# A change to a kernel

A Trainium2 kernel in raw Bass. Each change is traced through the code before it is run; then its result is given, and at the end why.

## The inputs

The reference program's inputs, by name, type and shape:

~~~text
L0_attn_hidden_states: float32 [8, 512, 256]
L0_attn_Wq: float32 [256, 384]
L0_attn_Wk: float32 [256, 384]
L0_attn_Wv: float32 [256, 384]
L0_attn_Wa: float32 [256, 6]
L0_attn_Wb: float32 [256, 6]
L0_attn_Wg: float32 [256, 384]
L0_attn_Wo: float32 [384, 256]
L0_attn_conv_q: float32 [384, 4]
L0_attn_conv_k: float32 [384, 4]
L0_attn_conv_v: float32 [384, 4]
L0_attn_rms_w: float32 [64]
L0_ffn_centroids: float32 [16, 256]
L0_ffn_gate_bias: float32 [16]
L0_ffn_wg_s: float32 [256, 256]
L0_ffn_wu_s: float32 [256, 256]
L0_ffn_wd_s: float32 [256, 256]
L0_ffn_wg: float32 [16, 256, 128]
L0_ffn_wu: float32 [16, 256, 128]
L0_ffn_wd: float32 [16, 128, 256]
L1_attn_W_K: float32 [16, 128, 256]
L1_attn_W_Q: float32 [16, 128, 256]
L1_attn_W_V: float32 [16, 128, 256]
L1_attn_W_O: float32 [256, 2048]
L1_ffn_lut: float32 [16]
L1_ffn_gate_idx: int32 [688, 256]
L1_ffn_up_idx: int32 [688, 256]
L1_ffn_down_idx: int32 [256, 688]
~~~

## The kernel

This version passes the check below. Parts that the changes do not touch are left out, as marked.

~~~python
from contextlib import ExitStack
import math
import numpy as np
import concourse.bass as bass
from concourse import mybir
ALU = mybir.AluOpType
ACT = mybir.ActivationFunctionType
F32 = mybir.dt.float32
F32R = mybir.dt.float32r
BF16 = mybir.dt.bfloat16
I32 = mybir.dt.int32
AX_X = mybir.AxisListType.X
P = 128
NB, T, D = 8, 512, 256
NT = T // P
KD = D // P
HEADS0, PAIRS = 6, 32
HALF = HEADS0 * PAIRS // 2
TAPS = 4
EPS = 1e-5
NEXP, NSHARED = 16, 2
# ... lines 22 to 27 stand in the diff
INTER_PAD = -(-INTER // P) * P
NM = INTER_PAD // P
LUTN = 16
FW = KD * INTER_PAD * 2 + NM * D
LC = FW // NB
# ... lines 33 to 36 left out
PI_MAX = 3.1415925
RSQRT_SEED = float(0x5F3759DF)
START = 1
# ... lines 40 to 53 stand in the diff
        causal = sb("causal", [P, P], BF16)
        half_pi = sb("half_pi", [P, 1])
        fws = sb("fws", [P, FW])
        xin = sb("xin", [P, NT, D])
        xr = sb("xr", [P, NT, D])
        xn = sb("xn", [P, NT, D])
# ... lines 60 to 96 left out
        mask = sb1("mask", [P, NT, NE])
        sg = [sb1(f"sg{i}", [P, T]) for i in range(2)]
        act = [sb1(f"act{i}", [P, T]) for i in range(2)]
        stage1.close()
        def split(name, shape):
# ... lines 102 to 113 stand in the diff
        negmax = sb("negmax", [P, NT])
        rsum = sb("rsum", [P, NT])
        rinv = sb("rinv", [P, NT])
        fsg = [sb(f"fsg{i}", [P, T]) for i in range(2)]
        ft = [sb(f"ft{i}", [P, T]) for i in range(2)]
        fa2 = split("fa2", [P, NM, T])
        def ffn_weights(part):
            w = fw2[part]
            return (w[:, 0:KD * INTER_PAD].rearrange("p (k n) -> p k n", k=KD),
                    w[:, KD * INTER_PAD:2 * KD * INTER_PAD].rearrange("p (k n) -> p k n", k=KD),
                    w[:, 2 * KD * INTER_PAD:].rearrange("p (m n) -> p m n", m=NM))
        s_const = sem("consts_loaded")
        s_made = sem("consts_made")
# ... lines 127 to 132 stand in the diff
        s_x1free = sem("x_taken_stage2")
        s_st1 = sem("x1_stored")
        s_st2 = sem("out_stored")
        s_kept1 = sem("residual_stored_stage1")
        s_xn = [sem(f"ln{n}_normalised") for n in range(4)]
        s_hTp = [sem(f"ln{n}_transposed") for n in range(4)]
        s_hTa = [sem(f"ln{n}_copied_by_scalar") for n in range(4)]
        s_hTv = [sem(f"ln{n}_copied_by_vector") for n in range(4)]
        s_lnc = [sem(f"ln{n}_chain") for n in range(4)]
        s_xdone = [sem(f"sublayer{n}_added") for n in range(4)]
# ... lines 143 to 167 left out
        s_up = sem("expert_up_product")
        s_silu = sem("expert_silu")
        s_act = sem("expert_activation")
        s_dn = sem("expert_down_product")
# ... lines 172 to 184 stand in the diff
        s_kl = sem("k_split")
        s_vh = sem("v_high")
        s_vl = sem("v_split")
# ... lines 188 to 196 left out
        s_o = sem("out_product_bank")
        s_ob = sem("out_product_added")
# ... lines 199 to 201 left out
        s_fg = sem("ffn_gate_product")
        s_fu = sem("ffn_up_product")
# ... lines 204 to 210 left out
        def rows(ap):
            return ap.rearrange("(n p) d -> p n d", p=P)
# ... lines 213 to 219 left out
        def prob_at(j):
            return ((0, 0), (1, 0), (2, 0), (1, 3 * P))[j]
        @block.sync
        def _(sp):
            for dst, src in ((w0s, w0), (wabs, wab), (cws, cw), (invfs, invf), (rmsws, rmsw), (wo0s, wo0),
# ... lines 225 to 230 stand in the diff
                sp.wait_ge(s_up, b * NE + START)
                for p in range(2):
                    sp.dma_start(wgu[p][:], wexp[p][:, 0:2 * D]).then_inc(s_w[p], 16)
                sp.wait_ge(s_dn, b * NE + START)
                for p in range(2):
                    sp.dma_start(wdn[p][:], wexp[p][:, 2 * D:]).then_inc(s_wd[p], 16)
                with sp.Fori(1, NE // 2) as i:
                    for p in range(2):
                        w = wexp[bass.ds(2 * i + p, 1), :, :].rearrange("a p n -> (a p) n")
                        sp.wait_ge(s_up, b * NE + 2 * i + p - 1 + START)
                        sp.dma_start(wgu[p][:], w[:, 0:2 * D]).then_inc(s_w[p], 16)
# ... lines 242 to 255 stand in the diff
                pool.sem_inc(s, START)
            pool.memset(ident[:], 0.0).then_inc(s_made, 1)
            pool.memset(ident_bf[:], 0.0).then_inc(s_made, 1)
# ... lines 259 to 271 left out
                               pattern=[[PAIRS, 3]], channel_multiplier=-1).then_inc(s_made2, 1)
            with pool.Fori(0, NB) as b:
                pool.wait_ge(s_acc, (b + 1) * NE + START)
# ... lines 275 to 300 stand in the diff
            sc.wait_ge(s_made2, 5)
            def layer_norm_copy(n, b):
                sc.wait_ge(s_hTp[n], b + 1)
                sc.activation(hT[:, 0, :], bank[0][:], ACT.Copy).then_inc(s_hTa[n], 1)
            with sc.Fori(0, NB) as b:
                layer_norm_copy(0, b)
                for hf in range(2):
                    for j, dst in enumerate((al, be, ge, go)):
                        sc.wait_ge(s_pa, b * 8 + hf * 4 + j + 1)
                        if j < 2:
                            sc.activation(dst[:, hf, :], bank[4 + j][0:HALF, :], ACT.Tanh, scale=0.5).then_inc(s_ga, 1)
                        else:
                            sc.activation(dst[:, hf, :], bank[4 + j][0:HALF, :], ACT.Silu).then_inc(s_ga, 1)
# ... lines 314 to 329 left out
                sc.activation(aff[:], bia[:], ACT.Exp, scale=-1.0).then_inc(s_ex, 1)
                for e in (0, 1):
                    sc.wait_ge(s_gu, b * NE + e + 1)
                    sc.activation(sg[e][:], bank[e][:], ACT.Silu).then_inc(s_silu, 1)
                with sc.Fori(2, NE, 2) as e:
                    for p in range(2):
                        sc.wait_ge(s_gu, b * NE + e + (p + 1))
                        sc.wait_ge(s_act, b * NE + e + (p - 1))
# ... lines 338 to 365 stand in the diff
                        for i in tiles:
                            ins = sc.activation(pr[:, i, 0:(i + 1) * P], score(i), ACT.Exp, bias=negmax[:, i:i + 1],
                                                accum_out=rsum[:, i:i + 1])
                    ins.then_inc(s_e, 1)
                def high_probs(g):
                    for n in range(3):
                        sc.wait_ge(s_t, 3 * g + n + 1)
                        high(p2[0][:, n, 0:PROB_COLS[n]], bank[2 + n][:, 0:PROB_COLS[n]], s_ph)
# ... lines 374 to 406 stand in the diff
                        sc.wait_ge(s_fm, b * NM + m - 1)
                    sc.activation(fsg[m % 2][:], bank[m % 2][:], ACT.Silu).then_inc(s_fs, 1)
                silu(0)
                for m in range(NM):
                    if m + 1 < NM:
# ... lines 412 to 424 stand in the diff
            v.memset(fws[:], 0.0)
            for k in range(KD):
                for j in range(2):
# ... lines 428 to 439 left out
            def layer_norm(n, b, src):
                done = [0]
                def link(ins):
                    done[0] += 1
                    ins.then_inc(s_lnc[n], 1)
                    v.wait_ge(s_lnc[n], b * LN_LINKS + done[0])
                for i in range(NT):
                    ins = v.bn_stats(stats[:, i, :], src[:, i, :])
                link(ins)
                v.tensor_tensor(mv[:, :, 0], stats[:, :, 1], stats[:, :, 4], ALU.add)
                v.tensor_tensor(rt[:, 0:NT], stats[:, :, 1], stats[:, :, 4], ALU.subtract)
                link(v.tensor_tensor(mv[:, :, 1], stats[:, :, 2], stats[:, :, 5], ALU.add))
                v.tensor_scalar(mv[:, :, 0], mv[:, :, 0], 0.5, None, ALU.mult)
                v.tensor_scalar(mv[:, :, 1], mv[:, :, 1], 1.0 / D, EPS, ALU.mult, ALU.add)
                link(v.tensor_tensor(rt[:, 0:NT], rt[:, 0:NT], rt[:, 0:NT], ALU.mult))
# ... lines 455 to 460 stand in the diff
                ins.then_inc(s_xn[n], 1)
# ... lines 462 to 471 stand in the diff
                    v.tensor_tensor(at(parts[1]), src, high_, ALU.subtract).then_inc(done, 1)
                else:
                    v.scalar_tensor_tensor(at(parts[1]), src, scale, high_, ALU.mult, ALU.subtract).then_inc(done, 1)
            with v.Fori(0, NB) as b:
                v.wait_ge(s_x0, (b + 1) * 16)
                layer_norm(0, b, xin)
                done = [0]
                def link(ins):
                    done[0] += 1
                    ins.then_inc(s_l0, 1)
                    v.wait_ge(s_l0, b * L0_LINKS + done[0])
                def conv_tile(n, dst, hf, quant, first):
                    v.wait_ge(s_pv, b * 8 + n + 1)
                    src = bank[n % 4][0:HALF, :]
# ... lines 486 to 498 left out
                for hf in range(2):
                    conv_tile(4 * hf + 0, ang, hf, 0, True)
                    conv_tile(4 * hf + 1, ang, hf, 1, False)
                    a, n_ = ang[:, hf, :], turns[:, hf, :]
# ... lines 503 to 509 left out
                for hf in range(2):
# ... lines 511 to 522 left out
                    v.tensor_tensor_scan(oo[h], al[h], t3[h], 0.0, ALU.mult, ALU.add).then_inc(s_scan, 1)
# ... lines 524 to 543 left out
                v.wait_ge(s_kept1, b + START)
# ... lines 545 to 547 left out
                ins.then_inc(s_x0free, 1)
                v.wait_ge(s_x0free, b + 1 + START)
# ... lines 550 to 562 left out
                for turn in range(2):
# ... lines 564 to 569 left out
                    dst = pick if turn == 0 else r2
# ... lines 571 to 585 left out
                def activate(g, p):
                    v.wait_ge(s_silu, g + 1)
                    v.wait_ge(s_up, g + 1 + START)
                    v.tensor_tensor(act[p][:], sg[p][:], bank[2 + p][:], ALU.mult).then_inc(s_act, 1)
                def accumulate(g, e, p):
                    v.wait_ge(s_dn, g + 1 + START)
                    v.wait_ge(s_acc, g + START)
# ... lines 593 to 595 left out
                    ins.then_inc(s_acc, 1)
                def lut_step(g, e):
                    v.tensor_scalar(ftmp[:], fidxs[:, bass.ds(b * LC, LC)], lutks[:, bass.ds(e, 1)],
                                    luts[:, bass.ds(e, 1)], ALU.is_equal, ALU.mult).then_inc(s_lut, 1)
                    v.wait_ge(s_lut, 2 * g + 1 + START)
                    v.tensor_tensor(fws[:, bass.ds(b * LC, LC)], fws[:, bass.ds(b * LC, LC)], ftmp[:],
                                    ALU.add).then_inc(s_lut, 1)
                activate(b * NE, 0)
                with v.Fori(0, NE - 2, 2) as e:
                    for p in range(2):
                        g = b * NE + e + p
                        v.wait_ge(s_lut, 2 * g + START)
# ... lines 608 to 610 left out
                activate(b * NE + NE - 1, 1)
                accumulate(b * NE + NE - 2, NE - 2, 0)
                accumulate(b * NE + NE - 1, NE - 1, 1)
# ... lines 614 to 636 stand in the diff
                        for i in tiles:
                            ins = v.tensor_reduce(negmax[:, i:i + 1], score(i), AX_X, ALU.max, negate=True)
                        ins.then_inc(s_mx, 1)
                def low_probs(g):
                    for n in range(3):
                        v.wait_ge(s_ph, 3 * g + n + 1)
                        low(p2, bank[2 + n][:, 0:PROB_COLS[n]], s_pl, lambda part: part[:, n, 0:PROB_COLS[n]])
                def low_z(g):
                    v.wait_ge(s_zh, g + 1)
                    low(z2, bank[0][:], s_zl)
                def invert_sums(g):
                    v.wait_ge(s_ob, g + START)
# ... lines 649 to 654 stand in the diff
                        for i in (2 * n, 2 * n + 1):
# ... lines 656 to 663 stand in the diff
                    if not last:
# ... lines 665 to 683 stand in the diff
                    if m >= 2:
                        v.wait_ge(s_fa, b * NM + m - 1)
                    v.tensor_tensor(ft[m % 2][:], fsg[m % 2][:], bank[2 + m % 2][:], ALU.mult).then_inc(s_fm, 1)
                def ffn_low(m):
                    v.wait_ge(s_fh, b * NM + m + 1)
                    low(fa2, ft[m % 2][:], s_fa, lambda part: part[:, m, :])
# ... lines 690 to 692 left out
                        ffn_product(m + 1)
                    ffn_low(m)
# ... lines 695 to 715 stand in the diff
            def project(dst, w):
                for k in range(KD):
                    ins = mm(dst, w(k), hT[:, k, :], start=(k == 0), stop=(k == KD - 1))
                return ins
            with pe.Fori(0, NB) as b:
                layer_norm_transpose(0, b)
                for hf in range(2):
# ... lines 723 to 728 left out
                    for kind, j, w in plan:
                        if hf == 1:
                            pe.wait_ge(s_cv if kind == "v" else s_ga, b * 8 + j + 1)
                        dst = bank[j if kind == "v" else 4 + j][0:HALF, :]
                        project(dst, w).then_inc(s_pv if kind == "v" else s_pa, 1)
                pe.wait_ge(s_cv, b * 8 + 8)
                for hf in range(2):
                    pe.wait_ge(s_sq, b * 2 + hf + 1)
                    for i in range(NT):
                        dst = bank[2][:, i * HEADS0 + 3 * hf:i * HEADS0 + 3 * hf + 3]
# ... lines 739 to 749 left out
                for i in range(NT):
                    dst = bank[6 + i // 2][:, (i % 2) * D:(i % 2 + 1) * D]
# ... lines 752 to 764 left out
                def gate_up(g, p, nload):
                    pe.wait_ge(s_w[p], nload * 16)
# ... lines 767 to 769 left out
                    project(bank[2 + p][:], lambda k: wgu[p][:, D + k * P:D + (k + 1) * P]).then_inc(s_up, 1)
                def gate_up_first(g, p, nload):
                    pe.wait_ge(s_w[p], nload * 16)
                    pe.wait_ge(s_lgc, b + 1)
                    project(bank[p][:], lambda k: wgu[p][:, k * P:(k + 1) * P]).then_inc(s_gu, 1)
                    project(bank[2 + p][:], lambda k: wgu[p][:, D + k * P:D + (k + 1) * P]).then_inc(s_up, 1)
                def down(g, p, nload):
                    pe.wait_ge(s_wd[p], nload * 16)
# ... lines 778 to 781 left out
                    ins.then_inc(s_dn, 1)
# ... lines 783 to 785 left out
                with pe.Fori(0, NE // 2 - 1) as i:
                    for p in (1, 0):
                        g = b * NE + 2 * i + (2 - p)
                        gate_up(g + 1, 1 - p, b * (NE // 2) + i + 2)
                        pe.wait_ge(s_acc, g - 1 + START)
                        down(g, p, b * (NE // 2) + i + (1 if p else 2))
                pe.wait_ge(s_acc, b * NE + NE - 2 + START)
                down(b * NE + NE - 1, 1, b * (NE // 2) + NE // 2)
            def mm3(dst, w, x, start, stop):
                mm(dst, w[0], x[0], start=start, stop=False)
                mm(dst, w[0], x[1], start=False, stop=False)
# ... lines 797 to 819 stand in the diff
                    for tiles in SCORE_BANKS:
                        for i in tiles:
                            dst = score(i)
                            mm3(dst, parts(q2, lambda t: t[:, i * P:(i + 1) * P]),
                                parts(k2, lambda t: t[:, 0:(i + 1) * P]), True, False)
                            ins = mm(dst[:, i * P:(i + 1) * P], ident_bf[:], causal[:], start=False, stop=True)
                        ins.then_inc(s_s, 1)
                def transpose_probs(g):
                    pe.wait_ge(s_e, g + 1)
                    for tiles in PROB_TILES:
                        for j in tiles:
                            n, c = prob_at(j)
                            for i in range(j, NT):
# ... lines 833 to 896 stand in the diff
_OUT = (NB, T, D)
def kernel(**inputs):
    import concourse.bacc as bacc
    from concourse.bass_utils import run_bass_kernel_spmd
    a = {k: np.asarray(v) for k, v in inputs.items()}
# ... lines 902 to 905 left out
    wq, wk, wv, wg = (a["L0_attn_W" + c] for c in "qkvg")
    w0 = np.stack([halves(wq, 0), halves(wk, 0), halves(wv, 0), halves(wv, 1), halves(wg, 0), halves(wg, 1)], 1)
    w0 = kt(w0.reshape(D, -1)).reshape(P, KD, 6, 2, HALF)
    wab = kt(np.concatenate([a["L0_attn_Wa"], a["L0_attn_Wb"]], 1)).reshape(P, KD, 2, HEADS0)
    cq, ck, cv = (a["L0_attn_conv_" + c].T for c in "qkv")
    cw = np.stack([halves(cq, 0), halves(ck, 0), halves(cv, 0), halves(cv, 1)])
    cw = cw.transpose(3, 0, 2, 1)
    invf = np.tile((1.0 / 10000.0 ** (np.arange(0, 64, 2, dtype=np.float32) / np.float32(64))).astype(np.float32), 3)
    rw = np.tile(a["L0_attn_rms_w"].reshape(PAIRS, 2), (3, 1))
    wo0 = a["L0_attn_Wo"].reshape(2, HALF, 2, D).transpose(1, 0, 2, 3)
    cent = kt(a["L0_ffn_centroids"].T)
    gb = np.tile(a["L0_ffn_gate_bias"], (P, NT, 1))
    gate = np.concatenate([a["L0_ffn_wg"], a["L0_ffn_wg_s"].reshape(D, NSHARED, P).transpose(1, 0, 2)])
    up = np.concatenate([a["L0_ffn_wu"], a["L0_ffn_wu_s"].reshape(D, NSHARED, P).transpose(1, 0, 2)])
    down = np.concatenate([a["L0_ffn_wd"], a["L0_ffn_wd_s"].reshape(NSHARED, P, D)])
    def ekt(w):
        return w.reshape(NE, KD, P, P).transpose(0, 2, 1, 3).reshape(NE, P, D)
# ... lines 923 to 931 stand in the diff
    fidx = np.concatenate([kt(padded(gi).T).reshape(P, -1), kt(padded(ui).T).reshape(P, -1),
                           padded(di.T).reshape(NM, P, D).transpose(1, 0, 2).reshape(P, -1)], 1)
# ... lines 934 to 940 stand in the diff
        arr = np.ascontiguousarray(arr)
        arrays[f"in_{name}"] = arr
        args.append(nc.dram_tensor(f"in_{name}", arr.shape, mybir.dt.from_np(arr.dtype), kind="ExternalInput").ap())
    args.append(nc.dram_tensor("out_x", _OUT, F32, kind="ExternalOutput").ap())
    two_layer_program(nc, *args)
    r = run_bass_kernel_spmd(nc, [arrays], core_ids=[0])
    return r.results[0]["out_x"]
~~~

## The check

Each version is built for the chip and then run in the instruction-level simulator with its race detector on. The run must end, and the outputs must be finite and agree with the reference within bounds. A version can fail by a data race, a semaphore race, a deadlock, NaN or inf, wrong values, a read of memory that it has not written, or a refusal by the build. The simulator fills memory that was never written with NaN and refuses most reads of bytes that still belong to an earlier tile.

## Change 1, to the kernel above

~~~diff
--- before.py
+++ after.py
@@ -22,6 +22,8 @@
 NE = NEXP + NSHARED
 SHARED_RATIO = 0.1
 NH, DH = 16, 128
+NPAIR = NH // 2
+QUADS = NH // 4 - 1
 SCALE = 1.0 / math.sqrt(DH)
 NEG = -1e10
 INTER = 688
@@ -40,14 +42,14 @@
 LN_LINKS = 14
 L0_LINKS = 50
 RC_LINKS = 19
-def two_layer_program(nc, x_in, w0, wab, cw, invf, rmsw, wo0, cent, gbias, wexp, iota16, lutk, wqkvo, fidx, lut, out):
+def two_layer_program(nc, x_in, w0, wab, cw, invf, rmsw, wo0, cent, gbias, wexp, iota16, lutk, wpair, fidx, lut, out):
     ctx = ExitStack()
     with ctx:
         def sb(name, shape, dt=F32):
             return ctx.enter_context(nc.sbuf_tensor(name, shape, dt))
         def sem(name):
             return ctx.enter_context(nc.semaphore(name))
-        x1 = nc.dram_tensor("x1_between_stages", [NB, T, D], F32, kind="Internal").ap()
+        x1 = nc.dram_tensor("x1_between_stages", [NB + 1, T, D], F32, kind="Internal").ap()
         bank = [ctx.enter_context(nc.psum_tensor(f"bank{i}", [P, 512], F32)) for i in range(8)]
         ident = sb("ident", [P, P])
         ident_bf = sb("ident_bf", [P, P], BF16)
@@ -102,12 +104,15 @@
             return [sb(f"{name}_{part}", shape, F32R) for part in ("high", "low")]
         fw2 = split("fw2", [P, FW])
         h2 = split("h2", [P, KD, T])
-        wraw = [sb(f"wraw{i}", [P, 4 * D]) for i in range(2)]
-        wqkv2 = [split(f"wqkv{i}", [P, 3, KD, DH]) for i in range(2)]
+        f2 = split("f2", [P, KD, T])
+        wraw = [sb(f"wraw{i}", [P, 6 * D]) for i in range(2)]
+        wraw_o = [sb(f"wraw_o{i}", [P, 2, D]) for i in range(2)]
+        wqk2 = [split(f"wqk{i}", [P, 2, KD, DH]) for i in range(2)]
+        wv2 = [split(f"wv{i}", [P, KD, 2 * DH]) for i in range(2)]
         wo2 = [split(f"wo{i}", [P, D]) for i in range(2)]
         q2 = split("q2", [P, T])
         k2 = split("k2", [P, T])
-        v2 = [split(f"v2{i}", [P, NT, DH]) for i in range(2)]
+        v2 = [split(f"v2{i}", [P, NT, 2, DH]) for i in range(2)]
         pr = sb("pr", [P, NT, T])
         p2 = split("p2", [P, 3, T])
         z2 = split("z2", [P, T])
@@ -127,6 +132,7 @@
         s_made2 = sem("consts_selected")
         s_setup = sem("setup_by_vector")
         s_set = sem("setup_chain")
+        s_pad = sem("extra_batch_stored")
         s_x0 = sem("x_loaded_stage1")
         s_x0free = sem("x_taken_stage1")
         s_x1 = sem("x_loaded_stage2")
@@ -172,13 +178,17 @@
         s_acc = sem("expert_added")
         s_lut = sem("lut_chain")
         s_wr = [sem(f"head_weights_loaded{i}") for i in range(2)]
-        s_wqh = sem("head_qkv_weights_high")
+        s_wro = [sem(f"out_weights_loaded{i}") for i in range(2)]
+        s_wrv = [sem(f"v_weights_loaded{i}") for i in range(2)]
+        s_wqh = sem("head_qk_weights_high")
+        s_wvh = sem("pair_v_weights_high")
+        s_wv = sem("pair_v_weights_split")
         s_woh = sem("head_out_weights_high")
-        s_wq = sem("head_qkv_weights_split")
+        s_wq = sem("head_qk_weights_split")
         s_wo = sem("head_out_weights_split")
         s_q = sem("q_product")
         s_k = sem("k_product")
-        s_v = sem("v_product")
+        s_v = sem("v_half_product")
         s_qh = sem("q_high")
         s_ql = sem("q_split")
         s_kh = sem("k_high")
@@ -225,6 +235,7 @@
                              (cents, cent), (gbiass, gbias), (iotas, iota16), (lutks, lutk), (luts, lut),
                              (fidxs, fidx)):
                 sp.dma_start(dst[:], src).then_inc(s_const, 16)
+            sp.dma_start(x1[NB, :, :], x_in[0, :, :]).then_inc(s_pad, 16)
             with sp.Fori(0, NB) as b:
                 sp.wait_ge(s_x0free, b + START)
                 sp.dma_start(xin[:], rows(x_in[bass.ds(b, 1), :, :].rearrange("a t d -> (a t) d"))).then_inc(s_x0, 16)
@@ -242,14 +253,37 @@
                         sp.wait_ge(s_dn, b * NE + 2 * i + p - 1 + START)
                         sp.dma_start(wdn[p][:], w[:, 2 * D:]).then_inc(s_wd[p], 16)
             sp.wait_ge(s_st1, 16 * NB)
+            sp.wait_ge(s_pad, 16)
+            sp.wait_ge(s_lut, 2 * NB * NE + START)
+            def pair_weights(p, w):
+                return ((s_wr[p], wraw[p][:, 0:4 * D], w[:, 0:4 * D]),
+                        (s_wrv[p], wraw[p][:, 4 * D:6 * D], w[:, 4 * D:6 * D]),
+                        (s_wro[p], wraw_o[p][:].rearrange("p h d -> p (h d)"), w[:, 6 * D:]))
+            def reload_pair(n, p, w):
+                qk, v_, o = pair_weights(p, w)
+                sp.wait_ge(s_wq, 2 * n - 2)
+                sp.dma_start(qk[1], qk[2]).then_inc(qk[0], 16)
+                sp.wait_ge(s_wv, n - 1)
+                sp.dma_start(v_[1], v_[2]).then_inc(v_[0], 16)
+                sp.wait_ge(s_wo, 2 * n - 2)
+                sp.dma_start(o[1], o[2]).then_inc(o[0], 16)
+            sp.dma_start(xin[:], rows(x1[0, :, :])).then_inc(s_x1, 16)
+            for p in range(2):
+                for loaded, dst, src in pair_weights(p, wpair[p]):
+                    sp.dma_start(dst, src).then_inc(loaded, 16)
             with sp.Fori(0, NB) as b:
-                sp.wait_ge(s_x1free, b + START)
-                sp.dma_start(xin[:], rows(x1[bass.ds(b, 1), :, :].rearrange("a t d -> (a t) d"))).then_inc(s_x1, 16)
-                with sp.Fori(0, NH // 2) as i:
+                next_x = rows(x1[bass.ds(b + 1, 1), :, :].rearrange("a t d -> (a t) d"))
+                sp.wait_ge(s_x1free, b + 1)
+                sp.dma_start(xin[:], next_x).then_inc(s_x1, 16)
+                with sp.Fori(1, NPAIR // 2) as i:
                     for p in range(2):
-                        sp.wait_ge(s_wo, b * NH + 2 * i + p - 1 + 2 * START)
-                        sp.dma_start(wraw[p][:], wqkvo[bass.ds(2 * i + p, 1), :, :].rearrange("a p n -> (a p) n")
-                                     ).then_inc(s_wr[p], 16)
+                        reload_pair(b * NPAIR + 2 * i + p, p,
+                                    wpair[bass.ds(2 * i + p, 1), :, :].rearrange("a p n -> (a p) n"))
+                for p in range(2):
+                    reload_pair(b * NPAIR + (NPAIR + p), p, wpair[p])
+            for p in range(2):
+                for loaded in (s_wr, s_wrv, s_wro):
+                    sp.wait_ge(loaded[p], 16 * (NB * NPAIR // 2 + 1))
         @block.gpsimd
         def _(pool):
             for s in (s_kept1,):
@@ -275,26 +309,31 @@
                 pool.dma_start(rows(x1[bass.ds(b, 1), :, :].rearrange("a t d -> (a t) d")), xr[:]).then_inc(s_st1, 16)
                 pool.wait_ge(s_st1, b * 16 + 16)
                 pool.sem_inc(s_kept1, 1)
-            pool.sem_inc(s_wo, 2 * START)
             pool.wait_ge(s_lut, 2 * NB * NE + START)
-            with pool.Fori(0, NB) as b:
-                def low_qkv(g, p):
-                    high, low = (w[:].rearrange("p c k n -> p (c k n)") for w in wqkv2[p])
-                    pool.wait_ge(s_wqh, g + 1)
-                    pool.tensor_tensor(low, wraw[p][:, 0:3 * D], high.bitcast(F32), ALU.subtract).then_inc(s_wq, 1)
-                def low_o(g, p):
-                    pool.wait_ge(s_woh, g + 1)
-                    pool.tensor_tensor(wo2[p][1][:], wraw[p][:, 3 * D:4 * D], wo2[p][0][:].bitcast(F32), ALU.subtract
-                                       ).then_inc(s_wo, 1)
-                low_qkv(b * NH, 0)
-                low_qkv(b * NH + 1, 1)
-                low_o(b * NH, 0)
-                with pool.Fori(0, NH // 2 - 1) as i:
-                    for p in range(2):
-                        g = b * NH + 2 * i + p
-                        low_o(g + 1, 1 - p)
-                        low_qkv(g + 2, p)
-                low_o(b * NH + NH - 1, 1)
+            def low_qk_weights(g, e, r):
+                high, low = (w[:].rearrange("p c k n -> p (c k n)") for w in wqk2[e])
+                pool.wait_ge(s_wqh, g + 1)
+                pool.tensor_tensor(low, wraw[r][:, 2 * e * D:2 * (e + 1) * D], high.bitcast(F32), ALU.subtract
+                                   ).then_inc(s_wq, 1)
+            def low_v_weights(n, r):
+                high, low = (w[:].rearrange("p k n -> p (k n)") for w in wv2[r])
+                pool.wait_ge(s_wvh, n + 1)
+                pool.tensor_tensor(low, wraw[r][:, 4 * D:6 * D], high.bitcast(F32), ALU.subtract).then_inc(s_wv, 1)
+            def low_out_weights(g, e, r):
+                pool.wait_ge(s_woh, g + 1)
+                pool.tensor_tensor(wo2[e][1][:], wraw_o[r][:, e, :], wo2[e][0][:].bitcast(F32), ALU.subtract
+                                   ).then_inc(s_wo, 1)
+            low_qk_weights(0, 0, 0)
+            low_qk_weights(1, 1, 0)
+            low_v_weights(0, 0)
+            low_v_weights(1, 1)
+            low_out_weights(0, 0, 0)
+            with pool.Fori(0, NB * NH // 4) as i:
+                for j in range(4):
+                    low_out_weights(4 * i + (j + 1), (j + 1) % 2, (j + 1) // 2 % 2)
+                    low_qk_weights(4 * i + (j + 2), j % 2, (j + 2) // 2 % 2)
+                    if j % 2:
+                        low_v_weights(2 * i + (j // 2 + 2), j // 2 % 2)
         @block.scalar
         def _(sc):
             sc.sem_inc(s_st2, 16)
@@ -338,28 +377,44 @@
                         sc.activation(sg[p][:], bank[p][:], ACT.Silu).then_inc(s_silu, 1)
             def high(dst, src, done, scale=1.0):
                 sc.activation(dst, src, ACT.Copy, scale=scale).then_inc(done, 1)
-            def layer_norm_high(n, b):
+            def layer_norm_high(n, b, dst, bank0):
                 sc.wait_ge(s_hTp[n], b + 1)
                 for k in range(KD):
-                    high(h2[0][:, k, :], bank[k][:], s_hTa[n])
+                    high(dst[0][:, k, :], bank[bank0 + k][:], s_hTa[n])
+            def high_qk(g):
+                sc.wait_ge(s_q, g + 1)
+                high(q2[0][:], bank[0][:], s_qh, SCALE)
+                sc.wait_ge(s_k, g + 1 + 2 * START)
+                high(k2[0][:], bank[1][:], s_kh)
+            def high_v(c, r, half, src):
+                sc.wait_ge(s_v, c + 1 + 3 * START)
+                high(v2[r][0][:, 2 * half:2 * half + 2].rearrange("p t h n -> p (t h n)"), src, s_vh)
+            def high_qk_weights(g, e, r, nload):
+                sc.wait_ge(s_wr[r], nload * 16)
+                sc.wait_ge(s_k, g - 1 + 2 * START)
+                high(wqk2[e][0][:].rearrange("p c k n -> p (c k n)"), wraw[r][:, 2 * e * D:2 * (e + 1) * D], s_wqh)
+            def high_v_weights(n, r, nload):
+                sc.wait_ge(s_wrv[r], nload * 16)
+                sc.wait_ge(s_v, 2 * n - 2 + 3 * START)
+                high(wv2[r][0][:].rearrange("p k n -> p (k n)"), wraw[r][:, 4 * D:6 * D], s_wvh)
+            def high_out_weights(g, e, r, nload):
+                sc.wait_ge(s_wro[r], nload * 16)
+                sc.wait_ge(s_o, 2 * g - 2 + 3 * START)
+                high(wo2[e][0][:], wraw_o[r][:, e, :], s_woh)
+            def open_batch(b):
+                layer_norm_high(2, b, h2, 0)
+                high_qk(b * NH)
+                high_v(b * NH, 0, 0, bank[5][:])
+                high_v(b * NH + 1, 0, 1, bank[2][:])
             sc.wait_ge(s_lut, 2 * NB * NE + START)
+            high_qk_weights(0, 0, 0, 1)
+            high_qk_weights(1, 1, 0, 1)
+            high_v_weights(0, 0, 1)
+            high_v_weights(1, 1, 1)
+            high_out_weights(0, 0, 0, 1)
+            open_batch(0)
             high(fw2[0][:], fws[:], s_fwh)
             with sc.Fori(0, NB) as b:
-                def high_qk(g):
-                    sc.wait_ge(s_q, g + 1)
-                    high(q2[0][:], bank[0][:], s_qh, SCALE)
-                    sc.wait_ge(s_k, g + 1)
-                    high(k2[0][:], bank[1][:], s_kh)
-                def high_v(g, p):
-                    sc.wait_ge(s_v, g + 1 + 2 * START)
-                    high(v2[p][0][:].rearrange("p t n -> p (t n)"), bank[5][:], s_vh)
-                def high_wqkv(g, p, nload):
-                    sc.wait_ge(s_wr[p], nload * 16)
-                    sc.wait_ge(s_v, g - 1 + 2 * START)
-                    high(wqkv2[p][0][:].rearrange("p c k n -> p (c k n)"), wraw[p][:, 0:3 * D], s_wqh)
-                def high_wo(g, p):
-                    sc.wait_ge(s_o, 2 * g - 2 + 3 * START)
-                    high(wo2[p][0][:], wraw[p][:, 3 * D:4 * D], s_woh)
                 def softmax(g):
                     for n, tiles in enumerate(SCORE_BANKS):
                         sc.wait_ge(s_mx, 3 * g + n + 1)
@@ -374,33 +429,31 @@
                 def high_z(g):
                     sc.wait_ge(s_z, g + 1)
                     high(z2[0][:], bank[0][:], s_zh)
-                high_wqkv(b * NH, 0, b * (NH // 2) + 1)
-                high_wqkv(b * NH + 1, 1, b * (NH // 2) + 1)
-                high_wo(b * NH, 0)
-                layer_norm_high(2, b)
-                high_qk(b * NH)
-                high_v(b * NH, 0)
-                with sc.Fori(0, NH // 2 - 1) as i:
-                    for p in range(2):
-                        g = b * NH + 2 * i + p
-                        softmax(g)
+                def head(i, j, last_pair=False, last=False):
+                    g = b * NH + (4 * i + j)
+                    def nload(pairs_on):
+                        return b * (NPAIR // 2) + (i + (pairs_on // 2 + 1))
+                    softmax(g)
+                    if not last:
                         high_qk(g + 1)
-                        high_wo(g + 1, 1 - p)
-                        high_probs(g)
-                        high_v(g + 1, 1 - p)
-                        high_wqkv(g + 2, p, b * (NH // 2) + i + 2)
-                        high_z(g)
-                g = b * NH + NH - 2
-                softmax(g)
-                high_qk(g + 1)
-                high_wo(g + 1, 1)
-                high_probs(g)
-                high_v(g + 1, 1)
-                high_z(g)
-                softmax(g + 1)
-                high_probs(g + 1)
-                high_z(g + 1)
-                layer_norm_high(3, b)
+                    on = (j + 1) // 2
+                    high_out_weights(g + 1, (j + 1) % 2, on % 2, nload(on))
+                    high_probs(g)
+                    if not last_pair:
+                        high_v(g + 2, (j // 2 + 1) % 2, j % 2, bank[5][:])
+                    on = (j + 2) // 2
+                    high_qk_weights(g + 2, j % 2, on % 2, nload(on))
+                    if j % 2:
+                        on = j // 2 + 2
+                        high_v_weights(b * NPAIR + (2 * i + on), on % 2, nload(on))
+                    high_z(g)
+                with sc.Fori(0, QUADS) as i:
+                    for j in range(4):
+                        head(i, j)
+                for j in range(4):
+                    head(QUADS, j, last_pair=j >= 2, last=j == 3)
+                open_batch(b + 1)
+                layer_norm_high(3, b, f2, 3)
                 def silu(m):
                     sc.wait_ge(s_fg, b * NM + m + 1)
                     if m >= 2:
@@ -412,13 +465,13 @@
                         silu(m + 1)
                     sc.wait_ge(s_fm, b * NM + m + 1)
                     high(fa2[0][:, m, :], ft[m % 2][:], s_fh)
-                sc.wait_ge(s_xdone[3], b + 1)
+                sc.wait_ge(s_xdone[3], b + 1 + START)
                 sc.dma_start(rows(out[bass.ds(b, 1), :, :].rearrange("a t d -> (a t) d")), xr[:]).then_inc(s_st2, 16)
             sc.wait_ge(s_st2, 16 * NB + 16)
         @block.vector
         def _(ve_):
             v = ve_
-            for s in (s_x0free, s_x1free, s_acc, s_lut, s_ob):
+            for s in (s_x0free, s_acc, s_lut, s_ob, s_xdone[3]):
                 v.sem_inc(s, START)
             v.wait_ge(s_const, 16 * CONST_DMAS)
             v.memset(mask[:], SHARED_RATIO).then_inc(s_setup, 1)
@@ -455,6 +508,8 @@
                 link(v.scalar_tensor_tensor(va[:, 0:NT], rt[:, 0:NT], 0.25, mv[:, :, 1], ALU.mult, ALU.add))
                 rsqrt(NT, link, 0)
                 assert done[0] == LN_LINKS
+                if n == 3:
+                    v.wait_ge(s_hTp[2], b + 2)
                 for i in range(NT):
                     ins = v.tensor_scalar(xn[:, i, :], src[:, i, :], mv[:, i, 0:1], ry[:, i:i + 1],
                                           ALU.subtract, ALU.mult)
@@ -462,10 +517,10 @@
                 if n < 2:
                     v.wait_ge(s_hTp[n], b + 1)
                     v.tensor_copy(hT[:, 1, :], bank[1][:]).then_inc(s_hTv[n], 1)
-                else:
-                    for k in range(KD):
-                        v.wait_ge(s_hTa[n], b * KD + k + 1)
-                        low(h2, bank[k][:], s_hTv[n], lambda part: part[:, k, :])
+            def layer_norm_low(n, b, dst, bank0):
+                for k in range(KD):
+                    v.wait_ge(s_hTa[n], b * KD + k + 1)
+                    low(dst, bank[bank0 + k][:], s_hTv[n], lambda part: part[:, k, :])
             def low(parts, src, done, at=lambda part: part[:], scale=None):
                 high_ = at(parts[0]).bitcast(F32)
                 if scale is None:
@@ -614,23 +669,26 @@
                 for e in (NE - 2, NE - 1):
                     v.wait_ge(s_lut, 2 * (b * NE + e) + START)
                     lut_step(b * NE + e, e)
+            def low_qk(g):
+                v.wait_ge(s_qh, g + 1)
+                low(q2, bank[0][:], s_ql, scale=SCALE)
+                v.wait_ge(s_kh, g + 1)
+                low(k2, bank[1][:], s_kl)
+            def low_v(c, r, half, src):
+                v.wait_ge(s_vh, c + 1)
+                low(v2[r], src, s_vl, lambda part: part[:, 2 * half:2 * half + 2].rearrange("p t h n -> p (t h n)"))
+            def open_batch(b):
+                low_qk(b * NH)
+                low_v(b * NH, 0, 0, bank[5][:])
+                low_v(b * NH + 1, 0, 1, bank[2][:])
             v.wait_ge(s_lut, 2 * NB * NE + START)
+            v.wait_ge(s_x1, 16)
+            layer_norm(2, 0, xin)
+            layer_norm_low(2, 0, h2, 0)
+            open_batch(0)
             v.wait_ge(s_fwh, 1)
             low(fw2, fws[:], s_fw)
             with v.Fori(0, NB) as b:
-                v.wait_ge(s_x1, (b + 1) * 16)
-                layer_norm(2, b, xin)
-                v.wait_ge(s_st2, b * 16 + 16)
-                v.tensor_copy(xr[:], xin[:]).then_inc(s_x1free, 1)
-                v.wait_ge(s_x1free, b + 1 + START)
-                def low_qk(g):
-                    v.wait_ge(s_qh, g + 1)
-                    low(q2, bank[0][:], s_ql, scale=SCALE)
-                    v.wait_ge(s_kh, g + 1)
-                    low(k2, bank[1][:], s_kl)
-                def low_v(g, p):
-                    v.wait_ge(s_vh, g + 1)
-                    low(v2[p], bank[5][:], s_vl, lambda part: part[:].rearrange("p t n -> p (t n)"))
                 def score_max(g):
                     for n, tiles in enumerate(SCORE_BANKS):
                         v.wait_ge(s_s, 3 * g + n + 1)
@@ -649,6 +707,7 @@
                     v.reciprocal(rinv[:], rsum[:]).then_inc(s_ri, 1)
                 def add_out(g):
                     v.wait_ge(s_ri, g + 1)
+                    v.wait_ge(s_x1free, b + 1)
                     v.wait_ge(s_ob, g + START)
                     for n in range(2):
                         v.wait_ge(s_o, 2 * g + n + 1 + 3 * START)
@@ -656,8 +715,8 @@
                             ins = v.scalar_tensor_tensor(xr[:, i, :], bank[6 + n][:, (i % 2) * D:(i % 2 + 1) * D],
                                                          rinv[:, i:i + 1], xr[:, i, :], ALU.mult, ALU.add)
                     ins.then_inc(s_ob, 1)
-                def head(h, p, first=False, last=False):
-                    g = b * NH + h
+                def head(i, j, first=False, last_pair=False, last=False):
+                    g = b * NH + (4 * i + j)
                     score_max(g)
                     if not first:
                         add_out(g - 1)
@@ -665,19 +724,26 @@
                         low_qk(g + 1)
                     low_probs(g)
                     invert_sums(g)
-                    if not last:
-                        low_v(g + 1, 1 - p)
+                    if not last_pair:
+                        low_v(g + 2, (j // 2 + 1) % 2, j % 2, bank[5][:])
                     low_z(g)
-                low_qk(b * NH)
-                low_v(b * NH, 0)
                 head(0, 0, first=True)
-                with v.Fori(0, NH // 2 - 1) as i:
-                    for p in (1, 0):
-                        head(2 * i + (2 - p), p)
-                head(NH - 1, 1, last=True)
+                v.wait_ge(s_st2, b * 16 + 16)
+                v.tensor_copy(xr[:], xin[:]).then_inc(s_x1free, 1)
+                with v.Fori(0, QUADS) as i:
+                    for j in (1, 2, 3, 4):
+                        head(i + j // 4, j % 4)
+                head(QUADS, 1)
+                v.wait_ge(s_x1, (b + 2) * 16)
+                layer_norm(2, b + 1, xin)
+                head(QUADS, 2, last_pair=True)
+                head(QUADS, 3, last_pair=True, last=True)
                 add_out(b * NH + NH - 1)
+                layer_norm_low(2, b + 1, h2, 0)
                 v.wait_ge(s_ob, b * NH + NH + START)
                 layer_norm(3, b, xr)
+                open_batch(b + 1)
+                layer_norm_low(3, b, f2, 3)
                 def ffn_product(m):
                     v.wait_ge(s_fs, b * NM + m + 1)
                     v.wait_ge(s_fu, b * NM + m + 1)
@@ -695,21 +761,22 @@
                 v.wait_ge(s_fd, b + 1)
                 for i in range(2):
                     x2 = xr[:, 2 * i:2 * i + 2, :].rearrange("p n d -> p (n d)")
-                    ins = v.tensor_tensor(x2, bank[4 + i][:], x2, ALU.add)
+                    ins = v.tensor_tensor(x2, bank[6 + i][:], x2, ALU.add)
                 ins.then_inc(s_xdone[3], 1)
         @block.tensor
         def _(pe):
             mm = pe.matmul
-            for s, n in ((s_dn, 1), (s_up, 1), (s_o, 3), (s_v, 2)):
+            for s, n in ((s_dn, 1), (s_up, 1), (s_o, 3), (s_v, 3), (s_k, 2)):
                 pe.sem_inc(s, n * START)
             pe.wait_ge(s_const, 16 * CONST_DMAS)
             pe.wait_ge(s_made2, 5)
             pe.wait_ge(s_setup, 2)
-            def layer_norm_transpose(n, b):
+            def layer_norm_transpose(n, b, bank0=0):
                 pe.wait_ge(s_xn[n], b + 1)
                 for k in range(KD):
                     for i in range(NT):
-                        ins = pe.transpose(bank[k][:, i * P:(i + 1) * P], xn[:, i, k * P:(k + 1) * P], ident[:])
+                        ins = pe.transpose(bank[bank0 + k][:, i * P:(i + 1) * P], xn[:, i, k * P:(k + 1) * P],
+                                           ident[:])
                 ins.then_inc(s_hTp[n], 1)
                 pe.wait_ge(s_hTa[n], (b + 1) * (1 if n < 2 else KD))
                 pe.wait_ge(s_hTv[n], (b + 1) * (1 if n < 2 else KD))
@@ -797,23 +864,35 @@
                 return mm(dst, w[1], x[0], start=False, stop=stop)
             def parts(pair, at):
                 return [at(t) for t in pair]
-            def project3(dst, w_at):
+            def project3(dst, w_at, x):
                 for k in range(KD):
-                    ins = mm3(dst, [w_at(part, k) for part in range(2)], parts(h2, lambda t: t[:, k, :]),
+                    ins = mm3(dst, [w_at(part, k) for part in range(2)], parts(x, lambda t: t[:, k, :]),
                               k == 0, k == KD - 1)
                 return ins
+            def make_qk(g, e):
+                pe.wait_ge(s_wq, g + 1)
+                project3(bank[0][:], lambda part, k: wqk2[e][part][:, 0, k, :], h2).then_inc(s_q, 1)
+                project3(bank[1][:], lambda part, k: wqk2[e][part][:, 1, k, :], h2).then_inc(s_k, 1)
+            def make_v(n, r, half, dst):
+                pe.wait_ge(s_wv, n + 1)
+                for i in range(2):
+                    for k in range(KD):
+                        at = (2 * half + i) * P
+                        ins = mm3(dst[:, 2 * i * DH:2 * (i + 1) * DH], parts(h2, lambda t: t[:, k, at:at + P]),
+                                  parts(wv2[r], lambda t: t[:, k, :]), k == 0, k == KD - 1)
+                ins.then_inc(s_v, 1)
+            def open_batch(b):
+                layer_norm_transpose(2, b)
+                make_qk(b * NH, 0)
+                pe.wait_ge(s_vl, b * NH)
+                make_v(b * NPAIR, 0, 0, bank[5])
+                make_v(b * NPAIR, 0, 1, bank[2])
+            layer_norm_transpose(2, 0)
+            make_qk(0, 0)
+            make_v(0, 0, 0, bank[5])
+            make_v(0, 0, 1, bank[2])
+            pe.wait_ge(s_vl, 2)
             with pe.Fori(0, NB) as b:
-                layer_norm_transpose(2, b)
-                def make_qk(g, p):
-                    pe.wait_ge(s_wq, g + 1)
-                    project3(bank[0][:], lambda part, k: wqkv2[p][part][:, 0, k, :]).then_inc(s_q, 1)
-                    project3(bank[1][:], lambda part, k: wqkv2[p][part][:, 1, k, :]).then_inc(s_k, 1)
-                def make_v(g, p):
-                    for i in range(NT):
-                        for k in range(KD):
-                            ins = mm3(bank[5][:, i * P:(i + 1) * P], parts(h2, lambda t: t[:, k, i * P:(i + 1) * P]),
-                                      parts(wqkv2[p], lambda t: t[:, 2, k, :]), k == 0, k == KD - 1)
-                    ins.then_inc(s_v, 1)
                 def scores(g):
                     pe.wait_ge(s_ql, g + 1)
                     pe.wait_ge(s_kl, g + 1)
@@ -833,64 +912,73 @@
                                 at = c + (i - j) * P
                                 ins = pe.transpose(bank[2 + n][:, at:at + P], pr[:, i, j * P:(j + 1) * P], ident[:])
                         ins.then_inc(s_t, 1)
-                def make_z(g, p):
+                def make_z(g, i, j):
+                    pe.wait_ge(s_vl, b * NH + (4 * i + (2 * (j // 2) + 2)))
                     done = 0
                     for n, tiles in enumerate(PROB_TILES):
                         pe.wait_ge(s_pl, 3 * g + n + 1)
-                        for j in tiles:
-                            n_, c = prob_at(j)
+                        for t_ in tiles:
+                            n_, c = prob_at(t_)
                             done += 1
-                            ins = mm3(bank[0][:, j * P:T], parts(v2[p], lambda t: t[:, j, :]),
-                                      parts(p2, lambda t: t[:, n_, c:c + T - j * P]), done == 1, done == NT)
+                            ins = mm3(bank[0][:, t_ * P:T], parts(v2[j // 2 % 2], lambda t: t[:, t_, j % 2, :]),
+                                      parts(p2, lambda t: t[:, n_, c:c + T - t_ * P]), done == 1, done == NT)
                     ins.then_inc(s_z, 1)
-                def project_out(g, p):
-                    pe.wait_ge(s_wo, g + 1 + 2 * START)
+                def project_out(g, e):
+                    pe.wait_ge(s_wo, g + 1)
                     pe.wait_ge(s_zl, g + 1)
                     pe.wait_ge(s_ob, g + START)
                     for n in range(2):
                         for i in (2 * n, 2 * n + 1):
                             ins = mm3(bank[6 + n][:, (i % 2) * D:(i % 2 + 1) * D],
-                                      parts(z2, lambda t: t[:, i * P:(i + 1) * P]), parts(wo2[p], lambda t: t[:]),
+                                      parts(z2, lambda t: t[:, i * P:(i + 1) * P]), parts(wo2[e], lambda t: t[:]),
                                       True, True)
                         ins.then_inc(s_o, 1)
-                def head(h, p, first=False, last=False):
-                    g = b * NH + h
+                def head(i, j, first=False, last_pair=False, last=False):
+                    g = b * NH + (4 * i + j)
                     if not first:
-                        project_out(g - 1, 1 - p)
+                        project_out(g - 1, (j + 1) % 2)
                     if not last:
-                        make_qk(g + 1, 1 - p)
+                        make_qk(g + 1, (j + 1) % 2)
                     transpose_probs(g)
+                    if not last_pair:
+                        pe.wait_ge(s_vl, g + 2)
+                        make_v(b * NPAIR + (2 * i + (j // 2 + 1)), (j // 2 + 1) % 2, j % 2, bank[5])
+                    if first:
+                        pe.wait_ge(s_xdone[3], b + START)
                     if not last:
-                        pe.wait_ge(s_vl, g + 1)
-                        make_v(g + 1, 1 - p)
                         pe.wait_ge(s_ql, g + 2)
-                    make_z(g, p)
+                    make_z(g, i, j)
                     if not last:
                         scores(g + 1)
-                make_qk(b * NH, 0)
-                make_v(b * NH, 0)
                 scores(b * NH)
                 head(0, 0, first=True)
-                with pe.Fori(0, NH // 2 - 1) as i:
-                    for p in (1, 0):
-                        head(2 * i + (2 - p), p)
-                head(NH - 1, 1, last=True)
+                with pe.Fori(0, QUADS) as i:
+                    for j in (1, 2, 3, 4):
+                        head(i + j // 4, j % 4)
+                head(QUADS, 1)
+                head(QUADS, 2, last_pair=True)
+                head(QUADS, 3, last_pair=True, last=True)
                 project_out(b * NH + NH - 1, 1)
-                layer_norm_transpose(3, b)
+                open_batch(b + 1)
+                layer_norm_transpose(3, b, 3)
                 pe.wait_ge(s_fw, 1)
+                pe.wait_ge(s_ql, b * NH + NH + 1)
+                pe.wait_ge(s_kl, b * NH + NH + 1)
+                pe.wait_ge(s_vl, b * NH + NH + 2)
                 gate, up, down = zip(ffn_weights(0), ffn_weights(1))
                 for m in range(NM):
                     m0 = m * P
                     if m >= 2:
                         pe.wait_ge(s_fs, b * NM + m - 1)
-                    project3(bank[m % 2][:], lambda part, k: gate[part][:, k, m0:m0 + P]).then_inc(s_fg, 1)
+                    project3(bank[m % 2][:], lambda part, k: gate[part][:, k, m0:m0 + P], f2).then_inc(s_fg, 1)
                     if m >= 2:
                         pe.wait_ge(s_fm, b * NM + m - 1)
-                    project3(bank[2 + m % 2][:], lambda part, k: up[part][:, k, m0:m0 + P]).then_inc(s_fu, 1)
+                    project3(bank[2 + m % 2][:], lambda part, k: up[part][:, k, m0:m0 + P], f2).then_inc(s_fu, 1)
                 pe.wait_ge(s_fa, b * NM + NM)
+                pe.wait_ge(s_ob, b * NH + NH + START)
                 for i in range(NT):
                     for m in range(NM):
-                        ins = mm3(bank[4 + i // 2][:, (i % 2) * D:(i % 2 + 1) * D],
+                        ins = mm3(bank[6 + i // 2][:, (i % 2) * D:(i % 2 + 1) * D],
                                   parts(fa2, lambda t: t[:, m, i * P:(i + 1) * P]), [w[:, m, :] for w in down],
                                   m == 0, m == NM - 1)
                 ins.then_inc(s_fd, 1)
@@ -923,9 +1011,11 @@
     wexp = np.concatenate([ekt(gate), ekt(up), down], 2)
     iota = np.tile(np.arange(NEXP, dtype=np.float32), (P, NT, 1))
     lutk = np.tile(np.arange(NE, dtype=np.float32), (P, 1))
-    qkv = np.stack([a["L1_attn_W_Q"], a["L1_attn_W_K"], a["L1_attn_W_V"]], 1)
-    qkv = qkv.reshape(NH, 3, DH, KD, P).transpose(0, 4, 1, 3, 2).reshape(NH, P, -1)
-    wqkvo = np.concatenate([qkv, a["L1_attn_W_O"].reshape(D, NH, DH).transpose(1, 2, 0)], 2)
+    wq1, wk1, wv1 = (a["L1_attn_W_" + c] for c in "QKV")
+    qk = np.stack([wq1, wk1], 1).reshape(NPAIR, 2, 2, DH, KD, P).transpose(0, 5, 1, 2, 4, 3).reshape(NPAIR, P, -1)
+    vw = wv1.reshape(NPAIR, 2, DH, KD, P).transpose(0, 4, 3, 1, 2).reshape(NPAIR, P, -1)
+    ow = a["L1_attn_W_O"].reshape(D, NPAIR, 2, DH).transpose(1, 3, 2, 0).reshape(NPAIR, P, -1)
+    wpair = np.concatenate([qk, vw, ow], 2)
     gi, ui, di = (a[f"L1_ffn_{n}_idx"] for n in ("gate", "up", "down"))
     def padded(idx):
         return np.concatenate([idx, np.full((INTER_PAD - INTER, D), LUTN, idx.dtype)])
@@ -934,7 +1024,7 @@
     lut = np.zeros((P, NE), np.float32)
     lut[:, :LUTN] = a["L1_ffn_lut"]
     named = dict(x=a["L0_attn_hidden_states"], w0=w0, wab=wab, cw=cw, invf=invf[:, None], rmsw=rw, wo0=wo0, cent=cent,
-                 gbias=gb, wexp=wexp, iota=iota, lutk=lutk, wqkvo=wqkvo, fidx=fidx, lut=lut)
+                 gbias=gb, wexp=wexp, iota=iota, lutk=lutk, wpair=wpair, fidx=fidx, lut=lut)
     nc = bacc.Bacc("TRN2", target_bir_lowering=False, num_devices=1)
     arrays, args = {}, []
     for name, arr in named.items():
~~~

### Trace

1. The hunks, in order.
 - Constants: NPAIR=8, QUADS=3. `x1` grows to NB+1=9 rows.
 - Buffers: `f2`, `wraw` 6*D, `wraw_o`, `wqk2`, `wv2`, `v2` [P,NT,2,DH].
 - Semaphores: s_pad, s_wro, s_wrv, s_wvh, s_wv are new; s_v now counts half products.
 - Sync: x1[8] is filled from x_in; weights load per pair and x one batch ahead.
 - GpSimd: one flat loop of 32 trips.
 - Scalar: `open_batch`, `head(i, j)`, weight copies running over the batch edge; `f2` uses banks 3 and 4.
 - Vector: LN 2 of batch b+1 moves between heads 13 and 14; the xr copy moves after head 0.
 - Tensor: `open_batch(b+1)` before LN 3; V halves in banks 5 and 2; down product in banks 6 and 7.
 - Host: `wpair` layout.

2. Space. Printed stage-two buffers: fw2 36864, h2 and f2 16384, wraw 12288, wraw_o 4096, wqk2 8192, wv2 8192, wo2 4096, q2 and k2 8192, v2 16384, pr 8192, p2 12288, z2 4096, fsg and ft 8192, fa2 24576: 172032 bytes. Idents, causal, fws, xin, xr and xn add 31744, giving 203776. The Trainium skill gives about 208 KiB usable, 212992. Some 9 KB remain for small statistics and whatever the omitted lines keep permanently; the full total cannot be formed.

3. Host layout. qk per pair is (P, head, q/k, KD, DH), width 1024 = 4*D. `wraw[r][:, 2*e*D:2*(e+1)*D]` takes one head's 512. V is (P, KD, head, DH), 512 wide, matching `wv2`. O is (DH, head, D), matching `wraw_o[r][:, e, :]`. The order fits.

4. Reuse of stage-one memory. Can a new load land in bytes still in use? Sync waits for s_st1 at 16*NB, s_pad, and s_lut at 2*NB*NE+START before the first pair. Scalar and GpSimd also wait for that s_lut. Vector waits for that s_lut too, and its s_x1 wait inherits s_st1. Those waits close it.

5. Load counts. Parity p loads once before the loop, then per batch i=1,2,3 and the trailing pair: 4 per batch, 33 in all; the final wait is 16*(64//2+1)=528. Pair 8b+2i+on has ordinal 4b+i+on//2+1, exactly `nload`. Last trip, b=7, head 15: out weights 128 and qk 129 use pair 64, V weights pair 65; all are loaded.
 GpSimd at i=31, j=3 makes out 128, qk 129, V 65, in Scalar's order.

6. Overwriting raw and split weights. `reload_pair(n)` waits s_wq 2n-2, s_wv n-1, s_wo 2n-2: both heads of pair n-2 are split, and each low part waited for its high part. qk weights g wait `s_k, g - 1 + 2 * START`, so k(g-2) is complete; V weights n wait for 2n-2 halves plus 3; out weights wait for head g-2. Initial increments 2, 3, 3 match these.

7. Can the loader stall in a cycle? Pair 2 waits behind s_x1free=b+1, after Vector's head 0. Head 0 uses pair 0 and qk(2) of pair 1, both already loaded. V weights of pair 2 are first wanted in Scalar's head 1, after its head-0 work, so no cycle.
 Middle: pair 4 qk needs s_wq 6, made in head 3; its V is wanted in head 5.
 End: pair 8 qk needs 14 (head 11), its out load needs s_wo 14 (head 12); V weights 8 are wanted at head 13 and qk 16 at head 14. Pair 9 qk needs 16 (head 13), and its V is wanted at head 15. Each supply precedes its use.

8. V halves. c=0,1 come from `open_batch`, c=g+2 from heads 0 to 13: 16 per batch. `make_v` in head g waits s_vl g+2, freeing bank 5. `make_z` waits for both halves: heads 12 to 15 wait for 14 or 16. At head 0 the destination is pair 1's v2[1]; its old readers, the previous batch's heads 14 and 15, precede it on Tensor. The two 256-column groups of a bank run one after the other; a later `first_mm` clears bits, not finished data.

9. Banks at the batch edge. Could LN 2 transposes into banks 0 and 1 meet readers? `project_out(15)` waits s_zl for bank 0, and `scores(15)` waited s_kl for bank 1. Bank 2 is free because `make_z(15)` waited s_pl. LN 3 writes banks 3 and 4, also covered by s_pl.
 FFN then uses banks 0 to 3: its waits on s_ql, s_kl (+NH+1) and s_vl (+NH+2) release 0, 1 and 2, and s_hTv[3] releases 3. Where the scores sit is left out; the passing order allows neither bank 5 nor 0, 1, 6, 7 without waits it does not have.
 Before the next scores, s_fa has shown all FFN gate/up reads complete.

10. Banks 6 and 7. Down waits `s_ob, b * NH + NH + START`, after add_out(15). The next batch's first `project_out` could overwrite Vector's residual read; head 0 waits `s_xdone[3], b + START`, with the START from Vector, so b finished batches are required. Scalar's store correspondingly waits b+1+START.

11. h2 and xn. New h2 writes follow s_hTp[2], whose transposes stand after all batch-b projections on Tensor; matmuls complete in program order. LN 3 would overwrite xn while LN 2 is transposed, but `v.wait_ge(s_hTp[2], b + 2)` precedes the xn write. LN 2 of b+1 follows LN 3 of b-1, whose transposes Vector saw through s_hTa[3]. f2 separates the FFN input from h2.

12. Edge order for deadlock. Vector: add_out(15), low LN 2, LN 3, open_batch, low LN 3. Scalar: high LN 2, q, k, V halves, high LN 3. Tensor: project_out(15), LN 2, q, k, V, LN 3. LN 3 on Vector needs only the LN 2 transposes; Tensor's LN 3 needs it before further work. Tensor's V halves need the old s_vl total 16(b+1), complete at head 13. No cycle appears.

13. xin and xr. LN 2 of b+1 waits s_x1 (b+2)*16; Sync issues that load after the copy's s_x1free=b+1. For b=7 it reads x1[8], written and waited for. The copy waits for the prior store, s_st2 b*16+16. Same-engine visibility matters because a Vector write is not automatically safe to read: `add_out` waits s_x1free and s_ob, and LN 3 waits the last s_ob.

14. No fault is found. The riskiest new access is Tensor reusing banks 0 to 2 for FFN while they hold the next batch's q, k and V; the s_ql, s_kl and s_vl waits before the FFN loop close it. Residual doubt is unseen permanent SBUF space and left-out lines. A pass is forecast.

Verdict before the run: it passes the check (chance of passing: 85 in 100).

### Result

The version passed the check.

## Why change 1 passed

A near version failed with a semaphore race:

~~~text
SemaphoreRace: The program ends on core 0 but no engine of the core is ordered after these semaphore increments. Wait for each on core 0 before the program ends (a plain Pool drain also waits for Pool's own DMAs):
  semaphore $173 out_weights_loaded1: SP (I-242) (incremented it to 528)
~~~

From that version to this one:

~~~diff
--- before.py
+++ after.py
@@ -282,4 +282,7 @@
                 for p in range(2):
                     reload_pair(b * NPAIR + (NPAIR + p), p, wpair[p])
+            for p in range(2):
+                for loaded in (s_wr, s_wrv, s_wro):
+                    sp.wait_ge(loaded[p], 16 * (NB * NPAIR // 2 + 1))
         @block.gpsimd
         def _(pool):
~~~

The easiest break is the tail of the prefetch. `reload_pair(b * NPAIR + (NPAIR + p), p, wpair[p])` also runs at b=7 and loads pairs 64 and 65, which no later batch uses. Parity 1 receives 33 loads on each semaphore, ending at 16·33=528.

Scalar consumes only part of this. Its last head takes out weights 128 and qk weights 129, both from pair 64, and V weights 65. No consumer waits for the 528 of `s_wro[1]` or `s_wr[1]`.

The near version lacked the closing loop over `(s_wr, s_wrv, s_wro)`, and the message names exactly `out_weights_loaded1`, incremented to 528 by SP. The added `sp.wait_ge(loaded[p], 16 * (NB * NPAIR // 2 + 1))` makes SP wait for that value. The rule, from the message, is that some engine must be ordered after each DMA's increment before the program ends.

The message does not list `s_wr[1]`. Why is not shown. The Trainium skill's page on DMA says completion is not FIFO per issuing engine, so the explicit wait on `s_wr[1]` is also sound.

Before the change each batch loaded only its own 16 heads' weights, so no spare load was left.

On a chip. No chip run of this version is shown, and a pass in the simulator leaves that open.

The trace in hindsight. Step 5 came nearest to this tail: it counted "33 in all", the final wait 528, and that at head 15 "out weights 128 and qk 129 use pair 64, V weights pair 65". It stopped there, using the final wait as a count check and not saying that pair 65's qk and out loads have no other waiter. Step 14 named the reuse of banks 0 to 2 as the riskiest access, not this tail. Step 2's space total and step 9's placement of the scores rested on left-out lines. The result settles for the checker that the build fits and that no data race or deadlock arises.

To carry over. When a loop is changed to load one round ahead, list the loads of its last trip that nobody consumes, and find for each completion semaphore a wait at the final value before the program ends.
